# Tail of the graph network kernel: last slot's first two batches summed in PSUM, and one normalise of the slot before moved to the vector engine

A Trainium2 kernel in raw Bass, reviewed for correctness before it was run.

## The reference

~~~python
import numpy as np
import jax
import jax.numpy as jnp
def _softmax(x, axis=-1):
    return jax.nn.softmax(x, axis=axis)
def _gelu(x):
    return jax.nn.gelu(x, approximate=True)
def _silu(x):
    return jax.nn.silu(x)
def _sigmoid(x):
    return jax.nn.sigmoid(x)
def _layernorm(x, axis=-1, eps=1e-05):
    m = jnp.mean(x, axis=axis, keepdims=True)
    v = jnp.var(x, axis=axis, keepdims=True)
    return (x - m) / jnp.sqrt(v + eps)
def _scatter_add(tgt, idx, src, axis=0):
    return tgt.at[idx].add(src)
def _segment_sum(src, seg, n):
    return jax.ops.segment_sum(src, seg, n)
kernel_name = 'mk_adj_resnorm_d1_adj_r2_10e70f'
def setup_inputs(seed: int=0):
    np.random.seed(seed)
    _w = jnp.asarray
    def _rec_inputs():
        import jax
        import jax.numpy as jnp
        _gk = jax.random.key(seed)
        x = 7.22e-05 + 1 * jax.random.normal(jax.random.fold_in(_gk, 1), (64, 128, 256), jnp.float32)
        _a = jax.random.bernoulli(jax.random.fold_in(_gk, 2), 0.125, (128, 128))
        _a = jnp.logical_or(_a, jnp.swapaxes(_a, -1, -2))
        _a = jnp.logical_or(_a, jnp.eye(128, dtype=bool))
        _af = _a.astype(jnp.float32)
        _af = _af * jax.random.uniform(jax.random.fold_in(_gk, 3), (128, 128), jnp.float32, 0.05, 0.00390622)
        adj = _af
        return (x, adj)
    x, adj = _rec_inputs()
    def _L0_gnn_setup():
        import jax, jax.numpy as jnp
        import numpy as np
        B, N, D, T = (64, 128, 256, 3)
        def _lin(v, W, b):
            return jnp.einsum('...i,oi->...o', v, W) + b
        key = jax.random.key(seed)
        ks = jax.random.split(key, 12)
        s2 = 1.0 / np.sqrt(2 * D)
        s1 = 1.0 / np.sqrt(D)
        return {'x': jax.random.normal(ks[0], (B, N, D), jnp.float32), 'in_mat': jax.random.uniform(ks[1], (N, N), jnp.float32) / N, 'out_mat': jax.random.uniform(ks[2], (N, N), jnp.float32) / N, 'w3_w': jax.random.normal(ks[3], (D, 2 * D), jnp.float32) * s2, 'w3_b': jnp.zeros((D,), jnp.float32), 'u3_w': jax.random.normal(ks[4], (D, D), jnp.float32) * s1, 'u3_b': jnp.zeros((D,), jnp.float32), 'w4_w': jax.random.normal(ks[5], (D, 2 * D), jnp.float32) * s2, 'w4_b': jnp.zeros((D,), jnp.float32), 'w5_w': jax.random.normal(ks[6], (D, 2 * D), jnp.float32) * s2, 'w5_b': jnp.zeros((D,), jnp.float32), 'u5_w': jax.random.normal(ks[7], (D, D), jnp.float32) * s1, 'u5_b': jnp.zeros((D,), jnp.float32)}
    _L0_gnn_all = _L0_gnn_setup()
    _L0_gnn_in = {k: v for k, v in _L0_gnn_all.items() if k in ('w3_w', 'w3_b', 'u3_w', 'u3_b', 'w4_w', 'w4_b', 'w5_w', 'w5_b', 'u5_w', 'u5_b')}
    del _L0_gnn_all
    return {'x': x, 'adj': adj, 'L0_gnn_w3_w': _L0_gnn_in['w3_w'], 'L0_gnn_w3_b': _L0_gnn_in['w3_b'], 'L0_gnn_u3_w': _L0_gnn_in['u3_w'], 'L0_gnn_u3_b': _L0_gnn_in['u3_b'], 'L0_gnn_w4_w': _L0_gnn_in['w4_w'], 'L0_gnn_w4_b': _L0_gnn_in['w4_b'], 'L0_gnn_w5_w': _L0_gnn_in['w5_w'], 'L0_gnn_w5_b': _L0_gnn_in['w5_b'], 'L0_gnn_u5_w': _L0_gnn_in['u5_w'], 'L0_gnn_u5_b': _L0_gnn_in['u5_b']}
def reference(x, adj, L0_gnn_w3_w, L0_gnn_w3_b, L0_gnn_u3_w, L0_gnn_u3_b, L0_gnn_w4_w, L0_gnn_w4_b, L0_gnn_w5_w, L0_gnn_w5_b, L0_gnn_u5_w, L0_gnn_u5_b):
    import jax
    import jax.numpy as jnp
    def _L0_gnn_ref(x, in_mat, out_mat, w3_w, w3_b, u3_w, u3_b, w4_w, w4_b, w5_w, w5_b, u5_w, u5_b):
        import jax, jax.numpy as jnp
        import numpy as np
        B, N, D, T = (64, 128, 256, 3)
        def _lin(v, W, b):
            return jnp.einsum('...i,oi->...o', v, W) + b
        h = x
        for _ in range(T):
            a_in = jnp.einsum('nm,bmd->bnd', in_mat, h)
            a_out = jnp.einsum('nm,bmd->bnd', out_mat, h)
            av = jnp.concatenate([a_in, a_out], axis=-1)
            z = jax.nn.sigmoid(_lin(av, w3_w, w3_b) + _lin(h, u3_w, u3_b))
            r = jax.nn.sigmoid(_lin(av, w4_w, w4_b) + _lin(h, u3_w, u3_b))
            hv = jnp.tanh(_lin(av, w5_w, w5_b) + _lin(r * h, u5_w, u5_b))
            h = (1.0 - z) * h + z * hv
        return h
    x = _layernorm(x + _L0_gnn_ref(x, adj, adj, L0_gnn_w3_w, L0_gnn_w3_b, L0_gnn_u3_w, L0_gnn_u3_b, L0_gnn_w4_w, L0_gnn_w4_b, L0_gnn_w5_w, L0_gnn_w5_b, L0_gnn_u5_w, L0_gnn_u5_b), axis=-1)
    return x
_drawn_inputs = setup_inputs
def setup_inputs(seed=0):
    import zlib
    import numpy as np
    out = dict(_drawn_inputs(seed))
    spreads = {'L0_gnn_w3_b': (0.0, 0.442),
     'L0_gnn_u3_b': (0.0, 0.387),
     'L0_gnn_w4_b': (0.0, 0.8),
     'L0_gnn_w5_b': (0.0, 0.1),
     'L0_gnn_u5_b': (0.0, 0.1)}
    factors = {'L0_gnn_w4_w': 3.296}
    for name, (base, spread) in spreads.items():
        noise = np.random.default_rng([zlib.crc32(name.encode()), seed]).standard_normal(out[name].shape)
        drawn = base * np.exp(spread * noise) if base else spread * noise
        out[name] = jnp.asarray(drawn.astype(out[name].dtype))
    for name, factor in factors.items():
        out[name] = (out[name] * factor).astype(out[name].dtype)
    return out
~~~

## The kernel before

This version passed the check below.

Parts that the change does not touch are left out, as marked.

~~~python
import math
from contextlib import ExitStack
import concourse.bass as bass
from concourse import mybir
F32 = mybir.dt.float32
F32R = mybir.dt.float32r
ALU = mybir.AluOpType
ACT = mybir.ActivationFunctionType
STEPS = 3
SLOTS = 4
P = 128
EPS = 1e-5
def build(nc, x_rows, first_rows, second_rows, lead, x_cols, w3_t, w4_t, w5_t, u5_t, biases, out_rows):
    N, B, D = out_rows.shape
    ROWS = 512
    GB = ROWS // N
    C = D // P
    HB = GB // 2
    HALF = ROWS // 2
    FR = STEPS * SLOTS
    ROUNDS = B // (GB * SLOTS)
    BLK = 32
    QUADS = P // BLK
    LINE = C * GB * BLK
    WIDE = QUADS * LINE
    DMA = 16
    assert N == P and C == 2 and GB == 4 and ROUNDS * GB * SLOTS == B
    turned_h = [nc.dram_tensor(f"turned_h{k}", [P, QUADS, LINE], F32).ap() for k in range(2)]
    turned_a = nc.dram_tensor("turned_a", [P, QUADS, LINE], F32).ap()
    ctx = ExitStack()
    with ctx:
        def sb(name, shape, dt=F32):
            return ctx.enter_context(nc.sbuf_tensor(name, shape, dt))
        def ps(name):
            return ctx.enter_context(nc.psum_tensor(name, [P, 2, ROWS], F32))
        def sem(name):
            return ctx.enter_context(nc.semaphore(name))
# ... lines 38 to 52 left out
        BZ, BR, BV = range(3)
# ... lines 54 to 174 left out
        PREPARED = (W4, W5, W3, U5)
        SUMMED = {W4: 1, W5: 2, W3: 4}
        def weight(k):
            return square[k - U3] if k in (U3, U5) else wsum[k]
        def y_bank(q, b):
            if q == SLOTS - 2:
                return by_batch(ps_a[:, b // HB, :])[:, b % HB, :]
# ... lines 182 to 186 left out
        def _(sp):
# ... lines 188 to 217 left out
            def store(i, q):
                sp.wait_ge(normed[q], GB * (i + 1))
                sp.dma_start(out_rows[:, bass.ds((SLOTS * i + q) * GB, GB), :],
                             y[q % 2][:, :, :]).then_inc(stored[q % 2], DMA)
# ... lines 222 to 243 left out
            sp.wait_ge(neg_half_ready, 1)
            sp.dma_start(xT[0][:, 1, :], x_cols[0, :, 1, :]).then_inc(xT_first[1], DMA)
            load_wide(W4)
            sp.dma_start(bias_in[:, :, :], biases).then_inc(bias_loaded, DMA)
# ... lines 248 to 258 left out
            EARLY = SLOTS
# ... lines 260 to 271 left out
            for hf in range(2):
                for b in range(hf * HB, (hf + 1) * HB):
                    sp.wait_ge(tail_normed[b], 1)
                sp.dma_start(out_rows[:, B - GB + hf * HB:B - GB + (hf + 1) * HB, :],
                             y_tail[:, hf * HB:(hf + 1) * HB, :]).then_inc(tail_stored, DMA)
            sp.wait_ge(stored[0], DMA * (SLOTS // 2 * ROUNDS + 1))
            sp.wait_ge(stored[1], DMA * (SLOTS // 2 * ROUNDS))
            sp.wait_ge(tail_stored, DMA * 2)
        @block.tensor
        def _(pe):
# ... lines 282 to 291 left out
            def first_aggregate(j):
                pe.wait_ge(rows_second if j == 1 else rows_first, DMA)
                for hf in range(2):
                    bank = by_chunk(ps_a[:, hf, :])
                    for bb in range(HB):
                        b = hf * HB + bb
                        for c in range(C):
                            done = nc.tensor.matmul(bank[:, c, bb * N:(bb + 1) * N],
                                                    x_first[j][:, b, c * P:(c + 1) * P],
                                                    adjT[:, :], start=True, stop=True)
                    done.then_inc(a_ready, 1)
            def aggregate(i, j, first=False):
                pe.wait_ge(hn_hi_ready, split_aggregates(i, j))
# ... lines 305 to 350 left out
            def part(dst, w, k, oc, kc, state, start, stop):
                return nc.tensor.matmul(dst[:, oc, :], w[k][:, kc, oc * P:(oc + 1) * P], state[:, kc, :],
                                        start=start, stop=stop, skip_group_check=True)
            def first_u():
                pe.wait_ge(u3_hi_ready, 1)
# ... lines 356 to 362 left out
                for kc in range(C):
                    pe.wait_ge(hT_lo_ready, kc + 1)
                    for oc in range(C):
                        part(ps_g[0], wt_hi, U3, oc, kc, hT_lo, False, False)
            def first_dense(dst, k, start, stop, done):
                pe.wait_ge(wt_hi_ready, PREPARED.index(k) + 1)
                pe.wait_ge(a_hi_ready, 2)
                for kc in range(C):
                    for oc in range(C):
                        part(dst, wt_hi, k, oc, kc, aT_hi, start and kc == 0, False)
                pe.wait_ge(a_lo_ready, 2)
                for kc in range(C):
# ... lines 375 to 377 left out
                for oc in range(C):
                    for kc in range(C):
                        end = part(dst, wt_lo, k, oc, kc, aT_hi, False, stop and kc == C - 1)
                    if done:
                        end.then_inc(done, 1)
            def keep_warm(n):
                for _ in range(n):
                    nc.tensor.transpose(ps_g[0][:, 0, 0:P], ident[:, :], ident[:, :])
            def first_round():
                pe.wait_ge(ident_ready, 1)
# ... lines 388 to 401 left out
                second_half(0, FR - 2, False)
            def frame(i, j, carry):
                second_half(i, j, carry)
                update_product(*after(i, j, 1), carry)
                aggregate(*after(i, j, 2))
                candidate(i, j)
            first_round()
            with nc.Fori(1, ROUNDS, engines=(pe.engine,), hint_back_edge=True) as i:
                update_product(i - 1, FR - 1, True)
                aggregate(i, 0)
                candidate(i - 1, FR - 2)
                second_half(i - 1, FR - 1, True)
                gate_z(i - 1, FR - 1)
                update_product(i, 0, True)
                aggregate(i, 1)
                candidate(i - 1, FR - 1)
                for j in range(FR - 2):
                    frame(i, j, True)
                second_half(i, FR - 2, True)
            last = ROUNDS - 1
            candidate(last, FR - 2)
            update_product(last, FR - 1, True)
            gate_r(last, FR - 1)
            def output(q, c, dst):
                for b in range(GB):
                    done = nc.tensor.transpose(by_batch(dst[:, b // HB, :])[:, b % HB, c * P:(c + 1) * P],
                                               hT[q][:, c, b * N:(b + 1) * N], ident[:, :])
                    if c == C - 1 and b % HB == HB - 1:
                        done.then_inc(y_transposed, 1)
            def last_gate_z(oc, hf):
                rows = slice(hf * HALF, (hf + 1) * HALF)
                for kc in range(C):
                    cols = slice(oc * P, (oc + 1) * P)
                    done = product(ps_g[1][:, oc, rows], wt_hi[W3][:, kc, cols], wt_lo[W3][:, kc, cols],
                                   aT_hi[:, kc, rows], aT_lo[:, kc, rows], False, kc == C - 1)
                done.then_inc(tail_zpre, 1)
            def last_output(c):
                for b in range(HB):
                    done = nc.tensor.transpose(y_bank(SLOTS - 1, b)[:, c * P:(c + 1) * P],
                                               hT[SLOTS - 1][:, c, b * N:(b + 1) * N], ident[:, :])
                if c == C - 1:
                    done.then_inc(y_transposed, 1)
            def last_part(source, c, start, stop):
                whole = nc.tensor.matmul(y_bank(SLOTS - 1, HB), source[:, c, HB * N:(HB + 1) * N],
                                         centring[:, (1 - c) * P:(3 - c) * P],
                                         start=start, stop=stop, skip_group_check=True)
                if stop:
                    whole.then_inc(y_transposed, 1)
                done = nc.tensor.matmul(y_bank(SLOTS - 1, GB - 1)[:, c * P:(c + 1) * P],
                                        source[:, c, (GB - 1) * N:GB * N], ident[:, :],
                                        start=start, stop=stop, skip_group_check=True)
                if stop:
                    done.then_inc(y_transposed, 1)
            pe.wait_ge(a_lo_ready, 2 * frames(last, FR - 1))
            for c in range(C):
                pe.wait_ge(h_ready, C * frames(last, FR - 2) - 1 + c)
                output(SLOTS - 2, c, ps_a)
            value(last, FR - 1, True)
            candidate(last, FR - 1)
            pe.wait_ge(r_ready, C * frames(last, FR - 1))
            for hf in range(2):
                for oc in range(C):
                    if hf == 1:
                        pe.wait_ge(tail_z, oc + 1)
                    last_gate_z(oc, hf)
            pe.wait_ge(z_ready, C * frames(last, FR - 2))
            for c in range(C):
                pe.wait_ge(tail_h, c + 1)
                last_output(c)
            pe.wait_ge(d_ready, C * frames(last, FR - 1))
            pe.wait_ge(xh_ready[SLOTS - 1], last + 1)
            pe.wait_ge(centring_ready, 1)
            last_part(xT[SLOTS - 1], C - 1, True, False)
            pe.wait_ge(tail_h, 3)
            last_part(hT[SLOTS - 1], 0, False, False)
            pe.wait_ge(tail_zd, 2 * C)
            last_part(dz, C - 1, False, True)
        @block.scalar
        def _(act):
            def first_a_high(j, hf):
                act.wait_ge(a_ready, 2 * frames(0, j) - 1 + hf)
                nc.scalar.copy(half(aT_hi, hf), by_chunk(ps_a[:, hf, :])).then_inc(a_hi_ready, 1)
            def a_high(i, j):
                act.wait_ge(a_moved, QUADS * DMA * split_aggregates(i, j))
                nc.scalar.copy(quads_first(aT_hi), by_block(aT)).then_inc(a_hi_ready, 2)
            def hn_high(i, j):
                if j < SLOTS:
                    act.wait_ge(x_loaded[j % 2], rows_loads(i, j))
                    src = x_in[j % 2]
                else:
                    act.wait_ge(moved[j % SLOTS], moves(i, j - SLOTS))
                    src = hn[j % SLOTS]
                nc.scalar.copy(hn_hi[:, :], flat(src[:, :, :, :, :])).then_inc(hn_hi_ready, 1)
            def h_high(i, j, c, first=False):
                if first:
                    act.wait_ge(xT_first[c], DMA)
                elif j < SLOTS:
                    act.wait_ge(xT_loaded[j], xT_loads(i, j))
                else:
                    act.wait_ge(h_ready, C * frames(i, j - SLOTS) - 1 + c)
                nc.scalar.copy(hT_hi[:, c, :], h_of(j)[:, c, :]).then_inc(hT_hi_ready, 1)
            def tanh_v(i, j):
                for oc in range(C):
                    act.wait_ge(vpre_ready, C * frames(i, j) - 1 + oc)
                    nc.scalar.activation(ps_v[:, oc, :], ps_v[:, oc, :], ACT.Tanh,
                                         bias=bias[:, BV, oc:oc + 1]).then_inc(v_ready, 1)
            def normalise(i, q):
                act.wait_ge(shift_ready[q], i + 1)
                act.wait_ge(stored[q % 2], DMA * turn(i, q))
                for b in range(GB):
                    nc.scalar.activation(y[q % 2][:, b, :].rearrange("p (c f i) -> p f c i", c=C, f=QUADS),
                                         hn[q][:, :, :, b, :], ACT.Identity, bias=shift[q][:, b:b + 1],
                                         scale=rstd[q][:, b:b + 1]).then_inc(normed[q], 1)
                act.wait_ge(normed[q], GB * (i + 1))
                act.dma_start(out_rows[:, bass.ds((SLOTS * i + q) * GB, GB), :],
                              y[q % 2][:, :, :]).then_inc(stored[q % 2], DMA)
            def frame(i, j, carry, following, second, first=False):
                if carry or j > 0:
                    tanh_v(*frame_before(i, j))
                for oc in range(C):
                    if following and not first:
                        h_high(*following, oc)
                    act.wait_ge(rpre_ready, C * frames(i, j) - 1 + oc)
                    nc.scalar.activation(r_sb[:, oc, :], ps_g[j % 2][:, oc, :], ACT.Sigmoid,
                                         bias=bias[:, BR, oc:oc + 1]).then_inc(r_ready, 1)
                    if first and oc == 0:
                        weight_high(W3)
                if second and not first:
                    hn_high(*second)
                for oc in range(C):
# ... lines 532 to 536 left out
                for oc in range(C):
                    act.wait_ge(zpre_ready, C * frames(i, j) - 1 + oc)
                    if (carry or j >= 2) and oc == 0:
                        act.wait_ge(zd_ready, C * frames(i, j - 2))
                    nc.scalar.activation(z[j % 2][:, oc, :], ps_g[j % 2][:, oc, :], ACT.Sigmoid,
# ... lines 542 to 551 left out
                if j == FR - 1:
                    normalise(i, 0)
                elif carry and j < SLOTS - 1:
                    normalise(i - 1, j + 1)
            def weight_high(k):
# ... lines 557 to 573 left out
            for j in range(1, FR - 2):
                frame(0, j, False, (0, j + 1), (0, j + 2))
            with act.Fori(1, ROUNDS) as i:
                frame(i - 1, FR - 2, True, (i - 1, FR - 1), (i, 0))
                frame(i - 1, FR - 1, True, (i, 0), (i, 1))
                for j in range(FR - 2):
                    frame(i, j, True, (i, j + 1), (i, j + 2))
            last = ROUNDS - 1
            frame(last, FR - 2, True, (last, FR - 1), None)
            j = FR - 1
            def scale(q, b):
                act.wait_ge(shift_ready[q], ROUNDS)
                if b == 0:
                    act.wait_ge(stored[q % 2], DMA * turn(last, q))
                if q == SLOTS - 2:
                    nc.scalar.activation(y[q % 2][:, b, :], y_bank(q, b), ACT.Identity, bias=shift[q][:, b:b + 1],
                                         scale=rstd[q][:, b:b + 1]).then_inc(normed[q], 1)
                else:
                    nc.scalar.activation(y[q % 2][:, b, :].rearrange("p (c f i) -> p f c i", c=C, f=QUADS),
                                         hn[q][:, :, :, b, :], ACT.Identity, bias=shift[q][:, b:b + 1],
                                         scale=rstd[q][:, b:b + 1]).then_inc(normed[q], 1)
            def last_tanh(frame_of, oc):
                act.wait_ge(vpre_ready, C * frames(last, frame_of) - 1 + oc)
                nc.scalar.activation(ps_v[:, oc, :], ps_v[:, oc, :], ACT.Tanh,
                                     bias=bias[:, BV, oc:oc + 1]).then_inc(v_ready, 1)
            tanh_v(last, j - 1)
            for oc in range(C):
                scale(0, oc)
                act.wait_ge(rpre_ready, C * frames(last, j) - 1 + oc)
                nc.scalar.activation(r_sb[:, oc, :], ps_g[1][:, oc, :], ACT.Sigmoid,
                                     bias=bias[:, BR, oc:oc + 1]).then_inc(r_ready, 1)
            scale(0, 2)
            for oc in range(C):
                act.wait_ge(rh_ready, C * frames(last, j) - 1 + oc)
                nc.scalar.copy(rh_hi[:, oc, :], rh[:, oc, :]).then_inc(rh_hi_ready, 1)
            scale(0, 3)
            for b in range(HB):
                scale(1, b)
            last_tanh(j, 0)
            last_tanh(j, 1)
            for hf in range(2):
                for oc in range(C):
                    rows = slice(hf * HALF, (hf + 1) * HALF)
                    act.wait_ge(tail_zpre, C * hf + oc + 1)
                    nc.scalar.activation(z[1][:, oc, rows], ps_g[1][:, oc, rows], ACT.Sigmoid,
                                         bias=bias[:, BZ, oc:oc + 1]).then_inc(tail_z, 1)
                if hf == 0:
                    scale(2, 0)
            for b in range(1, GB):
                scale(2, b)
            q = SLOTS - 1
            def centre(b):
                act.wait_ge(neg_mean_ready[q], last + 1 + b // HB)
                nc.scalar.activation(y_tail[:, b, :], y_bank(q, b), ACT.Identity,
                                     bias=neg_mean[q][:, b:b + 1]).then_inc(tail_centred[b // HB], 1)
            def scale_centred(b):
                act.wait_ge(rstd_ready[q], last + 1 + b // HB)
                act.wait_ge(tail_centred[b // HB], 1)
                nc.scalar.activation(y_tail[:, b, :], y_tail[:, b, :], ACT.Identity,
                                     scale=rstd[q][:, b:b + 1]).then_inc(tail_normed[b], 1)
            act.wait_ge(y_transposed, 4)
            nc.scalar.activation(y_tail[:, HB, :], y_bank(q, HB), ACT.Square, scale=1.0 / math.sqrt(D),
                                 accum_out=meanvar[q][:, HB, 1:2]).then_inc(tail_variance, 1)
            centre(0)
            scale_centred(0)
            act.wait_ge(rstd_ready[q], last + 2)
            act.wait_ge(tail_variance, 1)
            nc.scalar.activation(y_tail[:, HB, :], y_bank(q, HB), ACT.Identity,
                                 scale=rstd[q][:, HB:HB + 1]).then_inc(tail_normed[HB], 1)
        @block.vector
        def _(dve):
            def statistics(i, q):
                dve.wait_ge(moved[q], moves(i, FR - SLOTS + q))
                for b in range(GB):
                    nc.vector.bn_stats(stats[q][:, b, :], hn[q][:, :, :, b, :]).then_inc(stats_ready[q], 1)
                dve.wait_ge(stats_ready[q], GB * (i + 1))
                dve.sem_inc(dve_passed, 1)
                for b in range(GB):
                    nc.vector.bn_aggr(meanvar[q][:, b, :], stats[q][:, b, :]).then_inc(meanvar_ready[q], 1)
            def transpose_blocks(i, j, again):
                dve.wait_ge(h_ready, C * frames(i, j))
                if again:
                    bi, bj = (i, j - 2) if j >= 2 else (i - 1, j - 2 + FR)
                    dve.wait_ge(moved[bj % SLOTS], moves(bi, bj))
                nc.vector.transpose(by_block(hb[j % 2]), quads_first(hT[j % SLOTS])).then_inc(hb_ready, 1)
            def transpose_a(i, j, first=False):
                dve.wait_ge(a_ready, 2 * frames(i, j))
# ... lines 661 to 664 left out
            def first_a_low(j, hf):
                dve.wait_ge(a_hi_ready, 2 * frames(0, j) - 1 + hf)
                nc.vector.tensor_tensor(half(aT_lo, hf), by_chunk(ps_a[:, hf, :]), f32(half(aT_hi, hf)),
                                        ALU.subtract).then_inc(a_lo_ready, 1)
            def a_low(i, j):
                dve.wait_ge(a_hi_ready, 2 * frames(i, j))
                nc.vector.tensor_tensor(quads_first(aT_lo), by_block(aT), f32(quads_first(aT_hi)),
                                        ALU.subtract).then_inc(a_lo_ready, 2)
            def hn_low(i, j):
                dve.wait_ge(hn_hi_ready, split_aggregates(i, j))
                src = x_in[j % 2] if j < SLOTS else hn[j % SLOTS]
                nc.vector.tensor_tensor(hn_lo[:, :], flat(src[:, :, :, :, :]), f32(hn_hi[:, :]),
                                        ALU.subtract).then_inc(hn_lo_ready, 1)
            def add_x(i, j):
                q = j % SLOTS
                dve.wait_ge(h_ready, C * frames(i, j))
                nc.vector.tensor_tensor(xT[q][:, :, :], xT[q][:, :, :], hT[q][:, :, :],
                                        ALU.add).then_inc(xh_ready[q], 1)
            def v_minus_h(i, j, c):
                dve.wait_ge(v_ready, C * frames(i, j) - 1 + c)
                nc.vector.tensor_tensor(dz[:, c, :], ps_v[:, c, :], h_of(j)[:, c, :],
                                        ALU.subtract).then_inc(d_ready, 1)
            def times_z(i, j, c):
                dve.wait_ge(d_ready, C * frames(i, j) - 1 + c)
                nc.vector.tensor_tensor(dz[:, c, :], dz[:, c, :], z[j % 2][:, c, :],
                                        ALU.mult).then_inc(zd_ready, 1)
            def new_h(i, j, c):
                dve.wait_ge(zd_ready, C * frames(i, j) - 1 + c)
                base = h_of(j)
                if j >= FR - SLOTS:
                    base = xT[j % SLOTS]
                    dve.wait_ge(xh_ready[j % SLOTS], i + 1)
                nc.vector.tensor_tensor(hT[j % SLOTS][:, c, :], dz[:, c, :], base[:, c, :],
                                        ALU.add).then_inc(h_ready, 1)
            def times_r(i, j, c):
                dve.wait_ge(r_ready, C * frames(i, j) - 1 + c)
                nc.vector.tensor_tensor(rh[:, c, :], r_sb[:, c, :], h_of(j)[:, c, :],
                                        ALU.mult).then_inc(rh_ready, 1)
            def rh_low(i, j, c):
                dve.wait_ge(rh_hi_ready, C * frames(i, j) - 1 + c)
                nc.vector.tensor_tensor(rh_lo[:, c, :], rh[:, c, :], f32(rh_hi[:, c, :]),
                                        ALU.subtract).then_inc(rh_lo_ready, 1)
            def h_low(i, j, c):
                dve.wait_ge(hT_hi_ready, C * frames(i, j) - 1 + c)
                nc.vector.tensor_tensor(hT_lo[:, c, :], h_of(j)[:, c, :], f32(hT_hi[:, c, :]),
                                        ALU.subtract).then_inc(hT_lo_ready, 1)
            def frame(i, j, carry, following, second, first=False, final=False):
                before = carry or j > 0
# ... lines 713 to 736 left out
                if first:
# ... lines 738 to 741 left out
                    nc.vector.tensor_tensor(adjT_lo[:, :], adjT[:, :], f32(adjT_hi[:, :]),
                                            ALU.subtract).then_inc(adj_lo_ready, 1)
                    for hf in range(2):
                        first_a_low(1, hf)
# ... lines 746 to 748 left out
                if final:
                    statistics(i, 0)
                if following and not first:
                    a_low(*following)
                if final:
                    return
                if j >= FR - 2:
                    statistics(i, j - (FR - 2))
                elif carry and j < SLOTS - 2:
                    statistics(i - 1, j + 2)
                if before and SLOTS <= bj < 2 * SLOTS:
                    add_x(bi, bj)
                if second:
# ... lines 762 to 766 left out
            def subtract_r():
                dve.wait_ge(wsum_ready, SUMMED[W3] - 1)
                nc.vector.tensor_tensor(wsum[W3][:, :, :], wsum[W3][:, :, :], wsum[W4][:, :, :],
                                        ALU.subtract).then_inc(wsum_ready, 1)
            def weight_low(k):
                dve.wait_ge(wt_hi_ready, PREPARED.index(k) + 1)
                nc.vector.tensor_tensor(wt_lo[k][:, :, :], weight(k)[:, :, :], f32(wt_hi[k][:, :, :]),
                                        ALU.subtract).then_inc(wt_lo_ready, 1)
            dve.wait_ge(lead_loaded, DMA)
            nc.vector.tensor_copy(wt_hi[U3][:, :, :], square[0][:, :, :]).then_inc(u3_hi_ready, 1)
            dve.wait_ge(u3_hi_ready, 1)
            nc.vector.tensor_tensor(wt_lo[U3][:, :, :], square[0][:, :, :], f32(wt_hi[U3][:, :, :]),
                                    ALU.subtract).then_inc(u3_lo_ready, 1)
            h_low(0, 0, 0)
            sum_halves(W4)
# ... lines 782 to 794 left out
            for j in range(1, FR - 2):
                frame(0, j, False, (0, j + 1), (0, j + 2))
            with dve.Fori(1, ROUNDS) as i:
                frame(i - 1, FR - 2, True, (i - 1, FR - 1), (i, 0))
                frame(i - 1, FR - 1, True, (i, 0), (i, 1))
                for j in range(FR - 2):
                    frame(i, j, True, (i, j + 1), (i, j + 2))
            last = ROUNDS - 1
            frame(last, FR - 2, True, (last, FR - 1), None, final=True)
            j = FR - 1
            v_minus_h(last, j - 1, 0)
            times_z(last, j - 1, 0)
            v_minus_h(last, j - 1, 1)
            new_h(last, j - 1, 0)
            times_z(last, j - 1, 1)
            new_h(last, j - 1, 1)
            def row_stats(q, b):
                nc.vector.bn_stats(stats[q][:, b, :], hn[q][:, :, :, b, :]).then_inc(stats_ready[q], 1)
            def last_aggr(q, batches):
                for b in batches:
                    nc.vector.bn_aggr(meanvar[q][:, b, :], stats[q][:, b, :]).then_inc(meanvar_ready[q], 1)
            def row_of_bank(q, b):
                nc.vector.bn_stats(stats[q][:, b, :], y_bank(q, b)).then_inc(stats_ready[q], 1)
            def bank_stats(q, hf):
                dve.wait_ge(y_transposed, 2 * (q - (SLOTS - 2)) + hf + 1)
                for b in range(hf * HB, (hf + 1) * HB):
                    row_of_bank(q, b)
            def bank_aggr(q, hf):
                dve.wait_ge(stats_ready[q], GB * last + HB * (hf + 1))
                last_aggr(q, range(hf * HB, (hf + 1) * HB))
            dve.wait_ge(moved[1], moves(last, FR - SLOTS + 1))
            for b in range(GB - 1):
                row_stats(1, b)
            times_r(last, j, 0)
            row_stats(1, GB - 1)
            dve.wait_ge(stats_ready[1], GB * ROUNDS)
            last_aggr(1, range(GB))
            times_r(last, j, 1)
            rh_low(last, j, 0)
            rh_low(last, j, 1)
            for hf in range(2):
                bank_stats(SLOTS - 2, hf)
            for hf in range(2):
                bank_aggr(SLOTS - 2, hf)
            def minus_h(c, rows, done):
                dve.wait_ge(v_ready, C * frames(last, j) - 1 + c)
                nc.vector.tensor_tensor(dz[:, c, rows], ps_v[:, c, rows], hT[SLOTS - 1][:, c, rows],
                                        ALU.subtract).then_inc(done, 1)
            def last_times_z(c, hf):
                rows = slice(hf * HALF, (hf + 1) * HALF)
                dve.wait_ge(tail_z, C * hf + c + 1)
                nc.vector.tensor_tensor(dz[:, c, rows], dz[:, c, rows], z[1][:, c, rows], ALU.mult).then_inc(tail_zd, 1)
            def add_base(c, hf=0):
                rows = slice(hf * HALF, (hf + 1) * HALF)
                dve.wait_ge(tail_zd, C * hf + c + 1)
                dve.wait_ge(xh_ready[SLOTS - 1], last + 1)
                nc.vector.tensor_tensor(hT[SLOTS - 1][:, c, rows], dz[:, c, rows], xT[SLOTS - 1][:, c, rows],
                                        ALU.add).then_inc(tail_h, 1)
            dve.wait_ge(rstd_ready[1], ROUNDS)
            dve.wait_ge(stored[1], DMA * turn(last, 1))
            for b in range(HB, GB):
                nc.vector.tensor_scalar(y[1][:, b, :].rearrange("p (c f i) -> p f c i", c=C, f=QUADS),
                                        hn[1][:, :, :, b, :], meanvar[1][:, b, 0:1], rstd[1][:, b:b + 1],
                                        ALU.subtract, ALU.mult).then_inc(normed[1], 1)
            minus_h(0, slice(0, ROWS), d_ready)
            minus_h(1, slice(0, ROWS), d_ready)
            dve.wait_ge(d_ready, C * frames(last, j) - 1)
            last_times_z(0, 0)
            add_base(0)
            dve.wait_ge(d_ready, C * frames(last, j))
            last_times_z(1, 0)
            add_base(1)
            last_times_z(0, 1)
            add_base(0, 1)
            last_times_z(1, 1)
            q = SLOTS - 1
            dve.wait_ge(y_transposed, 3)
            row_of_bank(q, 0)
            row_of_bank(q, 1)
            for hf in range(2):
                part = slice(hf * HB, (hf + 1) * HB)
                if hf == 0:
                    bank_aggr(q, hf)
                    dve.wait_ge(meanvar_ready[q], GB * last + HB)
                else:
                    dve.wait_ge(y_transposed, 5)
                    row_of_bank(q, GB - 1)
                    dve.wait_ge(stats_ready[q], GB * ROUNDS - 1)
                    last_aggr(q, (GB - 1,))
                    dve.wait_ge(meanvar_ready[q], GB * ROUNDS - 1)
                    dve.wait_ge(tail_variance, 1)
                nc.vector.tensor_scalar(var_eps[q][:, part], meanvar[q][:, part, 1], EPS, None,
                                        ALU.add).then_inc(var_eps_ready[q], 1)
            dve.wait_ge(rstd_ready[q], last + 1)
            nc.vector.tensor_scalar(y_tail[:, 1, :], y_bank(q, 1), meanvar[q][:, 1, 0:1], rstd[q][:, 1:2],
                                    ALU.subtract, ALU.mult).then_inc(tail_normed[1], 1)
            nc.vector.tensor_scalar(y_tail[:, 3, :], y_bank(q, 3), meanvar[q][:, 3, 0:1], None,
                                    ALU.subtract).then_inc(tail_centred_last, 1)
            dve.wait_ge(tail_centred_last, 1)
            dve.wait_ge(rstd_ready[q], last + 2)
            nc.vector.tensor_scalar(y_tail[:, 3, :], y_tail[:, 3, :], rstd[q][:, 3:4], None,
                                    ALU.mult).then_inc(tail_normed[3], 1)
        @block.gpsimd
        def _(pool):
            def scale_and_shift(i, q, part=slice(0, GB), nth=1, in_loop=True):
                pool.wait_ge(meanvar_ready[q], GB * i + part.stop)
                if in_loop:
                    pool.sem_inc(pool_passed, 1)
                nc.gpsimd.tensor_scalar(var_eps[q][:, part], meanvar[q][:, part, 1], EPS, None,
                                        ALU.add).then_inc(var_eps_ready[q], 1)
                nc.gpsimd.tensor_scalar(neg_mean[q][:, part], meanvar[q][:, part, 0], -1.0, None,
                                        ALU.mult).then_inc(neg_mean_ready[q], 1)
                pool.wait_ge(var_eps_ready[q], i + nth)
                nc.gpsimd.tensor_tensor(rstd[q][:, part], var_eps[q][:, part], neg_half[:, part],
                                        ALU.pow).then_inc(rstd_ready[q], 1)
                pool.wait_ge(rstd_ready[q], i + nth)
                pool.wait_ge(neg_mean_ready[q], i + nth)
                nc.gpsimd.tensor_tensor(shift[q][:, part], neg_mean[q][:, part], rstd[q][:, part],
                                        ALU.mult).then_inc(shift_ready[q], 1)
            nc.gpsimd.memset(ident[:, :], 0.0).then_inc(ident_zero, 1)
            pool.wait_ge(ident_zero, 1)
            nc.gpsimd.affine_select(out=ident[:, :], in_=ident[:, :], compare_op=ALU.not_equal, fill=1.0,
                                    base=0, pattern=[[-1, P]], channel_multiplier=1).then_inc(ident_ready, 1)
            nc.gpsimd.memset(neg_half[:, :], -0.5).then_inc(neg_half_ready, 1)
# ... lines 919 to 921 left out
            nc.gpsimd.affine_select(out=centring[:, P:2 * P], in_=centring[:, P:2 * P], compare_op=ALU.not_equal,
                                    fill=1.0 - 1.0 / D, base=0, pattern=[[-1, P]],
                                    channel_multiplier=1).then_inc(centring_ready, 1)
            with pool.Fori(1, ROUNDS) as i:
                for q in range(SLOTS):
                    scale_and_shift(i - 1, q)
            last = ROUNDS - 1
            for q in (0, 1, 2):
                scale_and_shift(last, q, in_loop=False)
            q = SLOTS - 1
            for hf in range(2):
                part = slice(hf * HB, (hf + 1) * HB)
                if hf == 0:
                    pool.wait_ge(meanvar_ready[q], GB * last + HB)
                    nc.gpsimd.tensor_scalar(neg_mean[q][:, part], meanvar[q][:, part, 0], -1.0, None,
                                            ALU.mult).then_inc(neg_mean_ready[q], 1)
                pool.wait_ge(var_eps_ready[q], last + hf + 1)
                nc.gpsimd.tensor_tensor(rstd[q][:, part], var_eps[q][:, part], neg_half[:, part],
                                        ALU.pow).then_inc(rstd_ready[q], 1)
def kernel(**inputs):
    import numpy as np
# ... lines 943 to 945 left out
    B, N, D = x.shape
    C, GB, QUADS, BLK = D // P, 4, 4, 32
# ... lines 948 to 967 left out
    for name, a in laid.items():
        a = np.ascontiguousarray(a)
        arrays[f"in_{name}"] = a
        args.append(nc.dram_tensor(f"in_{name}", a.shape, mybir.dt.from_np(a.dtype), kind="ExternalInput").ap())
    args.append(nc.dram_tensor("out", (N, B, D), F32, kind="ExternalOutput").ap())
# ... lines 973 to 976 left out
~~~

## The change

For the last slot, the output rows of batches 0 and 1 are now formed on the tensor engine. Identity matmuls put the transposed `xT[SLOTS - 1]` into PSUM, and the transposed `dz` is accumulated on top. The `xT` part can run before the gate is finished, and two vector additions (`add_base(0)` and `add_base(1)`) leave the critical chain. The vector time freed takes over the scaling of batch 1 of slot 2 through `scale_from_bank(2, 1)`, which relieves the scalar engine.

~~~diff
--- before.py
+++ after.py
@@ -434,13 +434,14 @@
                     cols = slice(oc * P, (oc + 1) * P)
                     done = product(ps_g[1][:, oc, rows], wt_hi[W3][:, kc, cols], wt_lo[W3][:, kc, cols],
                                    aT_hi[:, kc, rows], aT_lo[:, kc, rows], False, kc == C - 1)
                 done.then_inc(tail_zpre, 1)
-            def last_output(c):
+            def last_output(source, c, start, stop):
                 for b in range(HB):
-                    done = nc.tensor.transpose(y_bank(SLOTS - 1, b)[:, c * P:(c + 1) * P],
-                                               hT[SLOTS - 1][:, c, b * N:(b + 1) * N], ident[:, :])
-                if c == C - 1:
+                    done = nc.tensor.matmul(y_bank(SLOTS - 1, b)[:, c * P:(c + 1) * P],
+                                            source[:, c, b * N:(b + 1) * N], ident[:, :],
+                                            start=start, stop=stop, skip_group_check=True)
+                if stop and c == C - 1:
                     done.then_inc(y_transposed, 1)
             def last_part(source, c, start, stop):
                 whole = nc.tensor.matmul(y_bank(SLOTS - 1, HB), source[:, c, HB * N:(HB + 1) * N],
                                          centring[:, (1 - c) * P:(3 - c) * P],
@@ -464,16 +465,18 @@
                     if hf == 1:
                         pe.wait_ge(tail_z, oc + 1)
                     last_gate_z(oc, hf)
             pe.wait_ge(z_ready, C * frames(last, FR - 2))
+            pe.wait_ge(xh_ready[SLOTS - 1], last + 1)
             for c in range(C):
-                pe.wait_ge(tail_h, c + 1)
-                last_output(c)
+                last_output(xT[SLOTS - 1], c, c == 0, False)
+            pe.wait_ge(tail_zd, C)
+            for c in range(C):
+                last_output(dz, c, False, True)
             pe.wait_ge(d_ready, C * frames(last, FR - 1))
-            pe.wait_ge(xh_ready[SLOTS - 1], last + 1)
             pe.wait_ge(centring_ready, 1)
             last_part(xT[SLOTS - 1], C - 1, True, False)
-            pe.wait_ge(tail_h, 3)
+            pe.wait_ge(tail_h, 1)
             last_part(hT[SLOTS - 1], 0, False, False)
             pe.wait_ge(tail_zd, 2 * C)
             last_part(dz, C - 1, False, True)
         @block.scalar
@@ -618,9 +621,9 @@
                     nc.scalar.activation(z[1][:, oc, rows], ps_g[1][:, oc, rows], ACT.Sigmoid,
                                          bias=bias[:, BZ, oc:oc + 1]).then_inc(tail_z, 1)
                 if hf == 0:
                     scale(2, 0)
-            for b in range(1, GB):
+            for b in range(HB, GB):
                 scale(2, b)
             q = SLOTS - 1
             def centre(b):
                 act.wait_ge(neg_mean_ready[q], last + 1 + b // HB)
@@ -835,8 +838,13 @@
             for hf in range(2):
                 bank_stats(SLOTS - 2, hf)
             for hf in range(2):
                 bank_aggr(SLOTS - 2, hf)
+            def scale_from_bank(q, b):
+                dve.wait_ge(rstd_ready[q], ROUNDS)
+                dve.wait_ge(normed[q], GB * last + b)
+                nc.vector.tensor_scalar(y[q % 2][:, b, :], y_bank(q, b), meanvar[q][:, b, 0:1], rstd[q][:, b:b + 1],
+                                        ALU.subtract, ALU.mult).then_inc(normed[q], 1)
             def minus_h(c, rows, done):
                 dve.wait_ge(v_ready, C * frames(last, j) - 1 + c)
                 nc.vector.tensor_tensor(dz[:, c, rows], ps_v[:, c, rows], hT[SLOTS - 1][:, c, rows],
                                         ALU.subtract).then_inc(done, 1)
@@ -859,12 +867,11 @@
             minus_h(0, slice(0, ROWS), d_ready)
             minus_h(1, slice(0, ROWS), d_ready)
             dve.wait_ge(d_ready, C * frames(last, j) - 1)
             last_times_z(0, 0)
-            add_base(0)
             dve.wait_ge(d_ready, C * frames(last, j))
             last_times_z(1, 0)
-            add_base(1)
+            scale_from_bank(2, 1)
             last_times_z(0, 1)
             add_base(0, 1)
             last_times_z(1, 1)
             q = SLOTS - 1
~~~

## The check

The check is the build for the chip, then a run in the instruction-level simulator with its race detector on. The run must end, and the outputs must be finite and agree with the reference within bounds. The ways it can end:

A. it passes
B. a data race: two accesses to the same memory (SBUF, PSUM or DRAM) that nothing orders, a PSUM bank conflict among them
C. a semaphore race: a wait that different increments can meet, or an increment or clear that is not ordered with a wait and can change what the wait sees
D. deadlock or hang: instructions wait on each other for ever, whether the build finds the cycle, the simulator stops, or the run times out
E. NaN or inf turns up in an output or on the way
F. wrong values: finite, but they differ from the reference by more than the check allows
G. a read of memory that was never written or still holds another tile's data, or an access out of bounds
H. the build refuses the kernel: no space, an operand or instruction that the hardware rules do not allow, or a check of the builder such as low-precision accumulation
I. the chip stops the program with an error

## The review, before the run

**PSUM accumulation in `last_output` (least trusted).** The calls run in this order: `xT` with c=0 and `start=True` for b=0 and b=1, `xT` with c=1 and no start, then `dz` with c=0 and c=1. The Trainium skill's PSUM page says a starting matmul clears the written-bits of the whole 2 KiB bank. A later matmul then adds where the bit is set and overwrites where it is clear.

With batches 0 and 1 in separate banks, c=1 overwrites clear columns and `dz` adds everywhere, which is right. If they shared a bank, b=1's start would clear b=0's bits on columns 0:128. `dz` would then overwrite `xT` there.

The lines of `y_bank` for the last slot are not shown, so this rests on evidence:
- In the passing version, scalar `centre(0)` reads `y_bank(q, 0)` after `neg_mean_ready`, and vector reads `y_bank(q, 1)` after `rstd_ready`. Nothing orders the two, so one shared bank would have been a bank conflict.
- `last_part` starts batches 2 and 3 separately and accumulates both, so those also need separate banks.
- The waits fit `ps_g[0]` for batches 0 and 1 (`z_ready` of frame FR-2) and `ps_v` for batches 2 and 3 (`d_ready`). That is two banks each.

The idiom of starting on one column half and writing the other without start is already used for batch 3.

**Earlier write of that bank.** The old `tail_h` wait is gone from in front of `last_output`. The last reader of `ps_g[0]` is the z sigmoid of frame FR-2, covered by `pe.wait_ge(z_ready, C * frames(last, FR - 2))`. Frame FR-1 uses `ps_g[1]`.

**Operands.** `xT[3]` was last written by `add_x`. The wait `xh_ready[SLOTS - 1], last + 1` now precedes the first read. `tail_zd` goes 1, 2 for half 0, then 3, 4. `pe.wait_ge(tail_zd, C)` therefore means both chunks of `dz` rows 0:256 are done. Later vector writes to `dz` touch rows 256:512 only.

**`tail_h`.** Only `add_base(0, 1)` remains, so the count reaches 1 and the wait is 1. It fills `hT[3][:, 0, 256:512]`, exactly what `last_part(hT, 0)` reads. The first half is no longer read.

**`y_transposed`.** `output` gives 2, `last_output(dz, 1)` gives 3, and `last_part` gives 4 and 5. The vector waits for 3 and 5 and the scalar wait for 4 still match.

**`scale_from_bank(2, 1)`.**
- Batches 0 and 1 of slot 2 share `ps_a[:, 0]`. `dve.wait_ge(normed[q], GB * last + b)` with b=1 waits for scalar's batch 0, so the two reads do not overlap.
- Scalar's batches 2 and 3 are in `ps_a[:, 1]`.
- `y[0]` must be free of slot 0's store. Scalar waited on `stored` before batch 0, and the vector wait inherits that order.
- `meanvar` and `rstd` are covered by `rstd_ready[2] >= ROUNDS`: ROUNDS-1 increments in the loop and one after it.

**`normed[2]` with two producers.** Before the vector wait at +1, only scalar can increment, and its batch 0 comes first in order. After that, batch 1 may finish before, between or after batches 2 and 3. The visible `store` waits for `GB * (i + 1)`, all four, as slot 1 already does with two producers.

A hidden half-store of slot 2, waiting for +2, could be met by batches 0 and 2. The final waits on `stored` are one above `SLOTS // 2 * ROUNDS` and one above `SLOTS // 2 * ROUNDS - 1`. That fits one extra increment of `DMA` on each semaphore. A half-store with a partial wait would already have raced for slot 1, where scalar and vector are unordered.

**Deadlock.** Vector now waits for scalar `scale(2, 0)`. `last_times_z(0, 1)` already depended on scalar passing that point through `tail_z >= 3`. `scale(2, 0)` needs only earlier statistics and slot 0's store. The tensor engine's `tail_zd >= 2` comes before the new vector wait.

**Numerics and shapes.** `xT + dz` equals the old `hT` value. FP32 identity matmuls on `xT` and `dz` are already in `last_part`. Subtract-then-multiply equals scale plus shift. Layouts are `[P, D]` on both sides.

Chances: A 86, B 4, C 4, D 1, E 0, F 4, G 0, H 1, I 0.
Forecast: A

## The result

The version passed the check.

## An earlier try

An earlier version of this change failed with a data race:

~~~text
PsumBankConflict: PSUM bank conflict (core 0): DVE READ(ps_a) and the earlier Activation READ(ps_a) both use PSUM bank 2, partitions 0-31, and nothing orders them: the earlier instruction is Activation instruction #651 and engine DVE is only synchronized with Activation instructions through #650. Two engines may not access one 2048-byte PSUM bank within the same 32-partition quadrant at the same time, reads included and whether or not their bytes overlap (here partitions 0-127 on Activation and 0-127 on DVE): the bank is one single-ported RAM per partition and the hardware does not arbitrate. On trn2 the NEFF runs to completion and NRT reports TRAINIUM_NC_ERROR_TYPE_PSUM_COLLISION (NRT_EXEC_COMPLETED_WITH_ERR, code 1004), a colliding read can return corrupted data and a colliding Activation or DVE write is mostly dropped; measured for every pairing of a PE write, an Activation read or write and a DVE read or write in one block, clean across quadrants and across banks. Order the two with a semaphore wait, or put them on different banks. (neuron-cc's scheduler fences such pairs, in a pass concourse does not run; Tile serializes the accesses to each PSUM bank.)
[cut]
~~~

From that version to this one:

~~~diff
--- before.py
+++ after.py
@@ -835,18 +835,19 @@
             times_r(last, j, 1)
             rh_low(last, j, 0)
             rh_low(last, j, 1)
             for hf in range(2):
                 bank_stats(SLOTS - 2, hf)
             for hf in range(2):
                 bank_aggr(SLOTS - 2, hf)
             def scale_from_bank(q, b):
                 dve.wait_ge(rstd_ready[q], ROUNDS)
+                dve.wait_ge(normed[q], GB * last + b)
                 nc.vector.tensor_scalar(y[q % 2][:, b, :], y_bank(q, b), meanvar[q][:, b, 0:1], rstd[q][:, b:b + 1],
                                         ALU.subtract, ALU.mult).then_inc(normed[q], 1)
             def minus_h(c, rows, done):
                 dve.wait_ge(v_ready, C * frames(last, j) - 1 + c)
                 nc.vector.tensor_tensor(dz[:, c, rows], ps_v[:, c, rows], hT[SLOTS - 1][:, c, rows],
                                         ALU.subtract).then_inc(done, 1)
             def last_times_z(c, hf):
                 rows = slice(hf * HALF, (hf + 1) * HALF)
                 dve.wait_ge(tail_z, C * hf + c + 1)
~~~

## Why

**The order of the two reads of slot 2's bank.** For slot 2, `y_bank` returns `by_batch(ps_a[:, b // HB, :])`, so batches 0 and 1 lie in the same bank. The scalar engine reads batch 0 in `scale(2, 0)`, and the vector engine now reads batch 1 in `scale_from_bank(2, 1)`.

The earlier try decides this point. It differed by one line, `dve.wait_ge(normed[q], GB * last + b)`, and failed on "DVE READ(ps_a) and the earlier Activation READ(ps_a)". The tool had the vector engine synchronised through #650 and the conflict at #651. That fits the code: `last_times_z(1, 0)` waits for `tail_z` at 2, the second sigmoid of half 0, and `scale(2, 0)` stands right after that sigmoid. `rstd_ready` comes from the Pool engine and says nothing about the scalar read. With the added wait the version passes.

**Why the value means batch 0.** The loop's `normalise` calls bring `normed[2]` to `GB * last`. The next scalar increment is batch 0, followed by batches 2 and 3 in program order. The vector engine's own increment comes after the wait. So `GB * last + 1` can only be reached through batch 0. Batches 2 and 3 use `ps_a[:, 1]`, the other bank.

**The output buffer.** `scale` waits on `stored[q % 2]` before batch 0 writes `y[0]`. `scale_from_bank` has no such wait and inherits the order through `normed`. Without the added line, no visible wait would order its write to `y[0]` after slot 0's store. The printed error does not reach that (not run separately).

**Accumulation over two chunks.** `last_output(xT[SLOTS - 1], c, c == 0, False)` starts only on chunk 0. That start clears the bank's written-bits, so chunk 1 overwrites clear columns, and both `dz` passes then add. With `start=True` on chunk 1 as well, the bits of chunk 0 would be cleared again, and `dz` would replace `xT` there: finite but wrong values (not run). Two batches in one bank would lose data the same way. The lines of `y_bank` for the last slot are left out, but the agreement with the reference supports separate banks.

**Operands.** `pe.wait_ge(xh_ready[SLOTS - 1], last + 1)` now stands before the first read of `xT[3]`. `pe.wait_ge(tail_zd, C)` means that rows 0:256 of both `dz` chunks are multiplied by z. The later multiplications write rows 256:512 only.

**Counts after two additions were removed.** `tail_h` now receives one increment, from `add_base(0, 1)`, and the tensor engine waits for 1. Had the wait stayed at 3, the tensor engine would stop before `last_part(hT[SLOTS - 1], 0, False, False)`. The vector engine, later in its own code, would stop at `y_transposed` 5, which comes only after that point: a hang (not run).

**Not settled.** The hidden store code for slot 2 is not visible. The pass shows only that the check raised nothing there. The guard on the earlier use of the last slot's bank, `z_ready`, also rests partly on hidden lines. No run shows whether the change saves time.

## On a chip

No chip run is shown, so speed and on-chip agreement stay open. The PSUM page of the Trainium skill says that wrong written-bits give wrong numbers without an error, and that two engines in one bank and quadrant raise a collision error with possibly corrupted reads. The code's start flags and the `normed` wait address both, but only the simulator has tested them here.

## The review in hindsight

The forecast was right. The step that decided it is the line "`dve.wait_ge(normed[q], GB * last + b)` with b=1 waits for scalar's batch 0, so the two reads do not overlap". It rests on noticing that batches 0 and 1 share `ps_a[:, 0]`. The earlier try, without that wait, failed at exactly this pair of reads.

The review also saw that the `y[0]` write inherits its order from scalar's wait on `stored`. It recounted `tail_h`, `tail_zd` and `y_transposed` with numbers. Its argument for separate banks was sound: in the version before, the unordered reads of `y_bank(q, 0)` and `y_bank(q, 1)` would otherwise have conflicted.

It gave the least trust to `last_output`, which is reasonable, since the lines of `y_bank` for the last slot are hidden. The earlier try failed for want of the single wait in `scale_from_bank`, which guards both the bank and the output buffer. The review lists both protections but does not say that removing one line loses both.

## What to carry to other kernels

When part of a PSUM evacuation moves to another engine, check which pieces share a bank and a 32-partition quadrant: two reads of one bank and quadrant by different engines need an order even at disjoint columns. A wait on the operands, such as `rstd_ready` here, need not give it. Where a wait on the other reader's completion count is to give it, check that no other increment can bring the count there and that the other engine does not touch the bank again unordered. When a transpose becomes an accumulation, check that in each bank and 32-partition quadrant the start stands on the first matmul and on no later one of the open groups, and that the other columns are first written on cleared bits, since a second start would clear the first one's bits.
